# A change to a kernel

A Trainium2 kernel in Tile. Each change is traced through the code before it is run; then its result is given, and at the end why.

## The inputs

From the reference program:

~~~python
kernel_name = 'mk_gnn_preln_d1_gnn_r8_0cdbfd'
_drawn_inputs = setup_inputs
def setup_inputs(seed: int=0):
    np.random.seed(seed)
    _w = jnp.asarray
    def _rec_inputs():
        import jax
        import jax.numpy as jnp
        _gk = jax.random.key(seed)
        x = -0.0008691 + 1 * jax.random.normal(jax.random.fold_in(_gk, 1), (6250, 128), jnp.float32)
        _s = jax.random.randint(jax.random.fold_in(_gk, 2), (100000,), 0, 6250, jnp.int32)
        _d = jax.random.randint(jax.random.fold_in(_gk, 3), (100000,), 0, 6250, jnp.int32)
        _loop = jnp.arange(6250, dtype=jnp.int32)
        src = jnp.concatenate([_s, _d, _loop])
        dst = jnp.concatenate([_d, _s, _loop])
        _o = jnp.argsort(dst, stable=True)
        src = src[_o]
        dst = dst[_o]
        return (x, src, dst)
    x, src, dst = _rec_inputs()
    def _L0_gnn_setup():
        import jax, jax.numpy as jnp
        import numpy as np
        N_NODES = 1250
        N_EDGES = 80000
        IN_CH = 128
        OUT_CH = 128
        key = jax.random.key(seed)
        k1, k2, k3, k4 = jax.random.split(key, 4)
        x = jax.random.normal(k1, (N_NODES, IN_CH), dtype=jnp.float32)
        edge_index = jax.random.randint(k2, (2, N_EDGES), 0, N_NODES, dtype=jnp.int64)
        bound = 1.0 / np.sqrt(2 * IN_CH)
        W = jax.random.uniform(k3, (OUT_CH, 2 * IN_CH), dtype=jnp.float32, minval=-bound, maxval=bound)
        b = jax.random.uniform(k4, (OUT_CH,), dtype=jnp.float32, minval=-bound, maxval=bound)
        return {'x': x, 'W': W, 'b': b, 'edge_index': edge_index}
    _L0_gnn_all = _L0_gnn_setup()
    _L0_gnn_in = {k: v for k, v in _L0_gnn_all.items() if k in ('W', 'b')}
    del _L0_gnn_all
    return {'x': x, 'src': src, 'dst': dst, 'L0_gnn_W': _L0_gnn_in['W'], 'L0_gnn_b': _L0_gnn_in['b']}
def setup_inputs(seed=0):
    import zlib
    import numpy as np
    out = dict(_drawn_inputs(seed))
    spreads = {}
    factors = {}
    for name, (base, spread) in spreads.items():
        noise = np.random.default_rng([zlib.crc32(name.encode()), seed]).standard_normal(out[name].shape)
        drawn = base * np.exp(spread * noise) if base else spread * noise
        out[name] = jnp.asarray(drawn.astype(out[name].dtype))
    for name, factor in factors.items():
        out[name] = (out[name] * factor).astype(out[name].dtype)
    return out
~~~

## The kernel

This version passes the check below. Parts that the changes do not touch are left out, as marked.

~~~python
import math
from contextlib import ExitStack
import concourse.bass as bass
import concourse.tile as tile
from concourse import mybir
from concourse.masks import make_identity
F32 = mybir.dt.float32
F32R = mybir.dt.float32r
F16 = mybir.dt.float16
BF16 = mybir.dt.bfloat16
I32 = mybir.dt.int32
I16 = mybir.dt.int16
# ... lines 13 to 16 left out
P = 128
FMAX = float.fromhex("0x1.fffffep+127")
FMAXR = float.fromhex("0x1.ffep+127")
VMAX = 1.0e30
WMAX = 1.0e30
EPS = 1e-5
MAGIC = 12582912.0
L = 125
LD = 49
WIN = 1792
# ... lines 27 to 36 stand in the diff
TL = 10
UL = 6
MID = 62
SQ = 64
WN = 14
PB = 12
DB = PB + 13
def divisor_near(n, target, most):
    return min((d for d in range(1, most + 1) if n % d == 0), key=lambda d: abs(d - target))
def gnn_kernel(tc, x, src, dst, W, b, out):
    nc = tc.nc
    N, C = x.shape
    E = src.shape[0]
    Q = N // L
# ... lines 51 to 65 stand in the diff
    T_ = nc.tensor
    S_ = nc.sync
    NPAD = P * LD
    def at(ap, offset, pattern):
        return bass.AP(tensor=ap.tensor, offset=ap.offset + offset, ap=pattern)
    def gather(o, table, idx):
        G_.indirect_dma_start(out=o, out_offset=None, in_=table,
                              in_offset=bass.IndirectOffsetOnAxis(ap=idx, axis=0))
    def iota(o, pattern, base, mult):
        G_.iota(o, pattern=pattern, base=base, channel_multiplier=mult, allow_small_or_imprecise_dtypes=True)
    with ExitStack() as ctx:
        const = ctx.enter_context(tc.tile_pool(name="const", bufs=1))
        dram = ctx.enter_context(tc.tile_pool(name="dram", bufs=1, space=DRAM))
# ... lines 79 to 81 left out
        M = dram.tile([P * (GR + 2), C], F32, name="M")
        M_v = M.rearrange("(k p) c -> p k c", p=P)
        bad = const.tile([1, 1], I32, name="bad")
        ident = const.tile([P, P], F32, name="ident")
# ... lines 86 to 88 left out
        with ExitStack() as body:
            body.enter_context(tc.manual_schedule())
            keep = body.enter_context(tc.tile_pool(name="keep", bufs=1))
            identb = keep.tile([P, P], BF16, name="identb")
# ... lines 93 to 95 left out
            X = keep.tile([P, Q * C], F32, name="X")
# ... lines 97 to 100 left out
            TQ, TD, TV = (T3[:, i] for i in range(3))
            Vb = [keep.tile([P, 512], F16, name=f"Vb{i}") for i in range(2)]
            zero = keep.tile([P, 512], BF16, name="zero")
            ridx = keep.tile([P, GR], I32, name="ridx")
            slim = keep.tile([P, GR], F32, name="slim")
            lane_dl = keep.tile([P, NS], I32, name="lane_dl")
            badc = keep.tile([P, 32], F32, name="badc")
            ones = keep.tile([P, P], F32, name="ones")
            nbias = keep.tile([P, LD + 1], F32, name="nbias")
            ends = keep.tile([P, LD + 1], F32, name="ends")
# ... lines 111 to 114 left out
            over_ = keep.tile([P, 1], F32, name="over_")
            mend_i = keep.tile([P, 1], I32, name="mend_i")
            mend = keep.tile([P, C], F32, name="mend")
            none = keep.tile([P, C], F32, name="none")
            state = {"gathered": 0, "ran": 0, "prev": None}
            def ring(i):
                s = i % GB * U * C
                return X[:, s:s + U * C].rearrange("p (u c) -> p u c", c=C)
# ... lines 123 to 129 stand in the diff
                k = state["ran"]
                state["ran"] = k + 1
                i, j = divmod(k, U)
                G = ring(i)
                if state["prev"] is not None:
                    V.scalar_tensor_tensor(G[:, j], state["prev"], slim[:, k:k + 1], G[:, j],
                                           op0=ALU.min, op1=ALU.max)
                state["prev"] = G[:, j]
# ... lines 138 to 145 stand in the diff
                ps_t = pre.enter_context(tc.tile_pool(name="ps_t", bufs=2, space=PSUM))
                ps_m = pre.enter_context(tc.tile_pool(name="ps_m", bufs=2, space=PSUM))
                dup_ = ps_d.tile([P, 2048], F32, name="dup")
                dup = dup_[:, :WIN]
                idle = dup_[:, WIN:]
                win0 = T3.rearrange("p t b s -> p (t b s)").bitcast(I32)[:, :2 * HWIN]
                for c0 in (0, HWIN):
                    e = S_ if c0 == 0 else A_
                    for p0, p1, o in ((1, 113, STEP - HWIN), (113, P - 1, 113 * STEP - HWIN), (0, 1, 0),
                                      (P - 1, P, E - 2 * HWIN)):
                        e.dma_start(win0[p0:p1, c0:c0 + HWIN], at(dst, o + c0, [[STEP, p1 - p0], [1, HWIN]]))
# ... lines 157 to 161 left out
                xs = X[:L].rearrange("l (q c) -> l q c", c=C)
                def load_x(q0):
                    for e, (p0, p1) in zip((S_, S_), PARTS):
                        e.dma_start(xs[p0:p1, q0:q0 + GQ], x_l[p0:p1, q0:q0 + GQ])
                load_x(0)
                S_.dma_start(w_sb, W)
                for r in (0, 32):
                    S_.dma_start(bsrc[r:r + 1], at(b, 0, [[C, 1], [1, C]]))
# ... lines 170 to 173 left out
                G_.affine_select(out=startc, in_=startc, compare_op=ALU.not_equal, fill=float(HWIN), base=0,
                                 pattern=[[1, 1]], channel_multiplier=1)
                G_.affine_select(out=startc, in_=startc, compare_op=ALU.not_equal, fill=float(E - HWIN), base=1 - P,
                                 pattern=[[1, 1]], channel_multiplier=1)
# ... lines 178 to 185 left out
                G_.affine_select(out=wrow, in_=wrow, compare_op=ALU.is_ge, fill=-2.0, base=SQ - 1,
                                 pattern=[[0, L + 1]], channel_multiplier=-1)
                G_.memset(wmask, 0.0)
                for step_, base in ((1, 0), (1, SQ)):
                    G_.affine_select(out=wmask, in_=wmask, compare_op=ALU.not_equal, fill=1.0, base=base,
                                     pattern=[[step_, Q]], channel_multiplier=-1)
# ... lines 192 to 207 left out
                KA = pool.tile([P, 64 + WIN], I16, name="KA")
                KB = pool.tile([P, 64 + WIN], I16, name="KB")
                dlc_ = pool.tile([P, 64 + WIN + 2], BF16, name="dlc_")
                dlc = dlc_[:, 64:64 + WIN]
                V.memset(badc, 0.0)
# ... lines 213 to 224 left out
                for v in Vb:
                    V.memset(v, 0.0)
                    V.memset(v[32:64], 1.0)
                def make_sel(q0, q1):
                    V.tensor_tensor(Sel[:, q0:q1],
                                    wmask[:, q0:q1].rearrange("k (q o) -> k q o", o=1).to_broadcast([P, q1 - q0, L + 1]),
                                    wrow.rearrange("k (o m) -> k o m", o=1).to_broadcast([P, q1 - q0, L + 1]), ALU.mult)
                make_sel(0, 30)
                warm = pool.tile([P, 1], F32, name="warm")
                A_.activation(warm, nthr2, AF.Sign)
                sums = pool.tile([P, 2], F32, name="sums")
                begin = pool.tile([P, 1], F32, name="begin")
                begin_i = pool.tile([P, 1], I32, name="begin_i")
                eq = [T3[:, i].rearrange("p l b -> p (l b)") for i in range(3)]
                junk = [t[:, 64:].bitcast(BF16) for t in (KA, KB)]
                for i in range(2):
                    A_.activation(junk[i][:, :HWIN], win0[:, i * HWIN:i * HWIN + HWIN], AF.Sign, scale=2.0, bias=nthr2,
                                  accum_out=sums[:, i:i + 1])
                A_.activation(mrow16[:, 0], mrow[:, 0], AF.Square, bias=half)
                A_.activation(mrow[:, 1], mrow[:, 0], AF.Square, scale=2.0, bias=half)
                V.scalar_tensor_tensor(begin, sums[:, 0:1], -0.5, startc, op0=ALU.mult, op1=ALU.add)
                V.scalar_tensor_tensor(begin, sums[:, 1:2], -0.5, begin, op0=ALU.mult, op1=ALU.add)
                V.tensor_scalar_min(begin, begin, float(E - WIN))
                V.tensor_copy(begin_i, begin)
                swin = pool.tile([P, WIN + 8], I32, name="swin")
                pk = pool.tile([P, OV + WIN], I32, name="pk")
                dwin = pk[:, OV:]
                big_ = pool.tile([P, OV + WIN], F32, name="big")
                big = big_[:, :WIN]
                gather(swin[:, :WIN], src.rearrange("(e o) -> e o", o=1), begin_i[:, 0:1])
                gather(dwin, dst.rearrange("(e o) -> e o", o=1), begin_i[:, 0:1])
# ... lines 256 to 259 left out
                def moments(q0, q1):
                    for q in range(q0, q1):
# ... lines 262 to 282 left out
                T_.transpose(p[:, :C], w_sb[:, C:], ident)
                T_.transpose(p[:, C:2 * C], w12, ident)
                A_.copy(wT, p[:, :2 * C])
                moments(0, GQ)
                scales(0, GQ)()
                V.tensor_copy(identb, ident)
                neg = pool.tile([P, P], BF16, name="neg")
                V.tensor_scalar_mul(neg, identb, -100.0)
                negb = pool.tile([P, P], BF16, name="negb")
                V.tensor_scalar_mul(negb, identb, -1.0)
                for r in range(2):
                    S_.dma_start(Bp[L:L + 1, r].bitcast(F32), at(frow, r * C, [list(frow.ap[0]), [0, Q], [1, C]]))
                S_.dma_start(M_v[:, 0], none)
                V.tensor_copy(IQ, row[:, 0, :Q].rearrange("p (q o) -> p q o", o=1).to_broadcast([P, Q, NBLK]))
                V.tensor_copy(IL, row[:, 1, :LD].rearrange("p (q o) -> p q o", o=1).to_broadcast([P, LD, NBLK]))
                for i in range(NBLK):
                    V.tensor_scalar_add(IW[:, :, i], row[:, 1, :WN], float(near[i]))
                V.tensor_scalar(nbias, row[:, 0], -2.0, -1.0, op0=ALU.mult, op1=ALU.add)
                for j, w_ in enumerate((swin, dwin)):
                    S_.dma_start(SC[j:j + 1], w_[:1, :1])
                for q0 in range(GQ, Q, GQ):
                    load_x(q0)
                kk = pool.tile([P, NS], F32, name="kk")
# ... lines 306 to 313 stand in the diff
                pos_h = pool.tile([P, 1], F32, name="pos_h")
                obias = pool.tile([P, 1], F32, name="obias")
                G_.memset(pos_h, 0.5)
                G_.memset(obias, -100.5)
                cnt_x = pool.tile([P, 1], F32, name="cnt_x")
                dpad = pool.tile([P, 1], F32, name="dpad")
                body_m = pool.tile([P, 1], F32, name="body_m")
                for t_, all_, last in ((cnt_x, 2 * LD - WIN, 2 * (LASTD + 1) - WIN), (dpad, LD + 1, LD + 2), (body_m, 1, 0)):
                    G_.memset(t_, float(all_))
                    G_.affine_select(out=t_, in_=t_, compare_op=ALU.not_equal, fill=float(last), base=1 - P,
                                     pattern=[[1, 1]], channel_multiplier=1)
                S_.dma_start(at(Bt, N * C, [[C, NPAD - N], [1, C]]), zero[:NPAD - N, :2 * C].bitcast(F32))
                fl = pool.tile([P, 2 * NBLK], F32, name="fl")
                fin_ = big[:, :2 * C]
                def finite(t, n_, m_, c):
                    for v, op, o in ((VMAX, ALU.is_lt, badc[:m_, c:c + 1]), (-VMAX, ALU.is_gt, badc[:m_, c + 1:c + 2])):
                        V.tensor_scalar(fin_[:m_, :n_], t, v, None, op0=op, op1=ALU.add, accum_out=o)
                        V.tensor_scalar(o, o, -1.0, float(n_), op0=ALU.mult, op1=ALU.add)
                def found():
                    V.tensor_tensor(fl[:, :1], sums[:, :1], sums[:, 1:], ALU.add)
                    V.tensor_tensor(fl[:, :1], fl[:, :1], fl[:, :1], ALU.mult)
                    V.tensor_scalar(fl[:, :1], fl[:, :1], float((2 * HWIN - 1) ** 2), None, op0=ALU.is_ge)
                    V.scalar_tensor_tensor(badc[:, 8:9], lane, 1.0, fl[:, :1], op0=ALU.is_ge, op1=ALU.mult)
# ... lines 337 to 341 left out
                def apart():
                    V.tensor_copy(bs[:, :P], spread.pop("p")[:1, :P])
                    V.tensor_tensor(bs[:, P:2 * P - 1], bs[:, 1:P], bs[:, :P - 1], ALU.subtract)
                    V.tensor_scalar(bs[:, 2 * P:3 * P - 1], bs[:, P:2 * P - 1], float(WIN), None, op0=ALU.is_ge, op1=ALU.add,
                                    accum_out=badc[:1, 9:10])
# ... lines 347 to 353 left out
                NP_ = Q // 2
                steps = [dict() for _ in range(NP_)]
                stage = acc[:L, :4 * GQ * C].rearrange("l (g q c) -> l g q c", g=4, c=C)
# ... lines 357 to 360 left out
                def turn(k):
                    pt = ps_t.tile([P, 2, P], F32, name="pt")
                    for j in range(2):
                        T_.transpose(pt[:, j, :L], hs[k % 2][:, j], ident[:L, :L])
                    A_.copy(hT[k % 2][:, :, :L], pt[:, :, :L])
                def where(k):
                    g, o = divmod(2 * k, GQ)
                    return g % 2, o
                def product(k):
                    pm = steps[k]["pm"] = ps_m.tile([P, 2, 2 * C], F32, name="pm")
                    T_.matmul(pm[:L], bsel, brow.rearrange("k (o c) -> k o c", o=1).to_broadcast([P, 2, 2 * C]),
                              start=True, stop=False)
                    for j in range(2):
                        T_.matmul(pm[:L, j], hT[k % 2][:, j, :L], wT, start=False, stop=j == 1)
                    if k + 1 < NP_:
                        scaled(k + 1)
                    g, o = where(k)
                    A_.copy(Bp[:L, 0, 2 * k:2 * k + 2], pm[:L, :, :C])
                    A_.copy(stage[:, g, o:o + 2], pm[:L, :, :C])
                def add_x(q0):
                    G_.dma_start(out=XA_l[:, q0:q0 + GQ], in_=x_l[:, q0:q0 + GQ], accum_op=ALU.add)
                def remainder(k):
                    pm = steps[k].pop("pm")
                    g, o = where(k)
                    T_.matmul(pm[:L, :, :C], negI[:L, :L], Bp[:L, 0, 2 * k:2 * k + 2], start=False, stop=True,
# ... lines 386 to 400 stand in the diff
                scaled(0)
                ln(2)
                vm = pool.tile([P, WIN], BF16, name="vm")
                q16 = pool.tile([P, WIN], BF16, name="q16")
                q2 = eq[2].bitcast(I16)
                d16 = pool.tile([P, WIN], I16, name="d16")
                s16 = pool.tile([P, WIN], I16, name="s16")
                sq = swin[:, :WIN]
                A_.activation(big, sq, AF.Identity, scale=1.0 / Q, bias=kbias)
                A_.activation(s16, sq, AF.Identity, bias=nthr)
                V.tensor_scalar(d16, dwin, nthr, None, op0=ALU.add)
                V.tensor_scalar(dlc, d16, 0.0, float(LD + 1), op0=ALU.max, op1=ALU.min)
                dlc64 = eq[0].bitcast(I16)
                lq = eq[1].bitcast(I16)
                V.tensor_scalar(dlc64, dlc, 64.0, None, op0=ALU.mult)
                V.tensor_scalar(vm, big, MAGIC, -(MAGIC + L), op0=ALU.add, op1=ALU.add)
                V.tensor_scalar(lq, vm, float(-Q), None, op0=ALU.mult)
                V.tensor_tensor(q2, s16, lq, ALU.add)
                V.tensor_tensor(KA[:, 64:], dlc64, q2, ALU.add)
                ln(2)
                A_.activation(big, sq, AF.Copy, scale=float(1 << PB))
                ln(2)
                V.tensor_copy(dlc_[:, 64 + WIN:64 + WIN + 1], dpad)
                V.tensor_scalar(q16, q2, nthr, float(-Q * L), op0=ALU.subtract, op1=ALU.add)
                ticks = {"n": 0}
                def keep_on(n, first=False):
                    for i in range(n):
                        T_.matmul(idle, identb, zero[:, :256], start=first and i == 0, stop=True, skip_group_check=True)
# ... lines 429 to 456 left out
                def far():
                    e = count(identb, last=True)
                    V.tensor_tensor(e, dlc, dlc_[:, 64 - SH - 1:64 - SH - 1 + WIN], ALU.is_equal)
                    flush(1)
                def outside(v):
                    e = count(neg)
                    V.tensor_scalar(e, dlc, v, None, op0=ALU.is_equal)
                    flush(1)
                def mine():
                    V.tensor_tensor(own, dlc, s16, ALU.is_equal)
                    def mm():
                        for c0 in range(0, WIN, 512):
                            c1 = min(c0 + 512, WIN)
                            T_.matmul(dup[:, c0:c1], neg, own[:, c0:c1], start=False, stop=False)
                    queue.append(mm)
                    flush(1)
                among = {i: [] for i in range(SH + 1)}
                among[5] += [lambda: A_.copy(KB[:, 64:], KA[:, 63:63 + WIN])]
                among[10] += [mine]
                among[12] += [lambda: outside(0.0), lambda: outside(float(LD + 1))]
                among[15] += [lambda: V.scalar_tensor_tensor(dwin, dlc, float(1 << DB), big, op0=ALU.mult, op1=ALU.add)]
                among[4] += [sel_rows]
                later = {}
                for q0, at_ in ((GQ, (1, 2, 3, 5)), (2 * GQ, (8, 10, 11, 13)), (3 * GQ, (17, 19, 20, 22)),
                                (4 * GQ, (26, 28, 29, 31))):
                    among[at_[0]].append(lambda a=q0: moments(a, a + GQ // 2))
# ... lines 483 to 489 stand in the diff
                    for f in among[i]:
                        f()
# ... lines 492 to 501 stand in the diff
                less = junk[0]
                for i in range(2):
# ... lines 504 to 536 stand in the diff
                    s = 1 << i
                    parts = ((0, OV + WIN - s),)
# ... lines 539 to 550 stand in the diff
                    for j in range(NBLK):
                        T_.matmul(pt[:, :, j], s[:, j * P:(j + 1) * P], identb[:, h0:h1], start=True, stop=True)
                    A_.copy(t[:, h0:h1], pt)
                own_n = pool.tile([P, 4], F32, name="own_n")
                def own_last(j):
                    c0, c1 = j * 512, min(j * 512 + 512, WIN)
                    n = c1 - c0
                    p = ps_m.tile([P, 512], F32, name="pm")
                    T_.matmul(p[:, :n], identb, dlc[:, c0:c1], start=True, stop=False)
                    T_.matmul(p[:, :n], negb, dlc_[:, 65 + c0:65 + c1], start=False, stop=False)
# ... lines 561 to 605 stand in the diff
                make_sel(40, Q)
                for r in range(2):
                    S_.dma_start(Sel[KROW + r:KROW + r + 1],
                                 at(mrow16, r * (L + 1), [list(mrow16.ap[0]), [0, Q], [1, L + 1]]))
                tick(8)
                spread_begin()
                finite(w_sb, 2 * C, P, 18)
                finite(bsrc[:1], C, 1, 20)
# ... lines 614 to 621 stand in the diff
                dl_b = dlc.rearrange("p (b s) -> p b s", s=P)
                V.tensor_tensor(fl[:, :NBLK], dl_b[:, :, 0], IW[:, 0], ALU.is_lt)
                V.tensor_scalar_min(fl[:, NBLK:], dl_b[:, :, P - 1], float(LD))
                V.tensor_tensor(fl[:, NBLK:], fl[:, NBLK:], IW[:, WN - 1], ALU.is_gt)
                V.tensor_reduce(badc[:, 7:8], fl, axis=mybir.AxisListType.X, op=ALU.add)
                V.tensor_tensor(badc[:, 7:8], badc[:, 7:8], body_m, ALU.mult)
                for v, op, o in ((VMAX, ALU.is_lt, badc[:L, 16:17]), (-VMAX, ALU.is_gt, badc[:L, 17:18])):
                    V.tensor_scalar(fin_[:L, :Q], mv[:, :, 1], v, None, op0=op, op1=ALU.add, accum_out=o)
                    V.tensor_scalar(o, o, -1.0, float(Q), op0=ALU.mult, op1=ALU.add)
# ... lines 631 to 633 left out
                V.tensor_copy(sdl_f, sdl[:, :1])
                V.tensor_scalar(mask[:, :GR], sdl, sdl_f, None, op0=ALU.is_equal, op1=ALU.add, accum_out=heads[:, :1])
                V.scalar_tensor_tensor(heads[:, 1:], heads[:, :1], float(P), lane, op0=ALU.mult, op1=ALU.add)
                p = ps_m.tile([P, 512], F32, name="pm")
                T_.matmul(p[:P - 1, :1], ident[:, 1:], heads[:, 1:], start=True, stop=True)
                V.tensor_scalar(badc[:, 5:6], heads[:, :1], float(MENDK), None, op0=ALU.is_gt)
                V.memset(mend_i, 0)
                V.tensor_copy(mend_i[:P - 1], p[:P - 1, :1])
                S_.dma_start(bb, at(b, 0, [[0, L], [1, C]]))
            with ExitStack() as main:
# ... lines 644 to 701 left out
                def square(t):
# ... lines 703 to 705 left out
                    for j in range(2):
                        src_ = pv[SQ * j:SQ * j + Q, :, j]
                        k0, k1 = SQ * j, SQ * j + Q
# ... lines 709 to 724 left out
                fill = {"most": 6}
# ... lines 726 to 765 left out
                wait, early = 3, 12
                def get_rows(limit):
                    n = 0
                    while to_get and n < limit and state["ran"] >= min(to_get[0][1] + U, GR):
                        d, k1 = to_get.pop(0)
                        gather(R[:, d], M[:(k1 + 1) * P, :], last_e[:, d:d + 1])
                        n += 1
                def more_rows(to):
                    n = 0
                    while len(between) > fill["most"]:
                        between.pop(0)()
                    while True:
                        if state["gathered"] < NG and state["ran"] > (state["gathered"] - GB + 1) * U:
                            gather_group()
                            get_rows(2)
                            if state["gathered"] == MENDK // U + GB + 2:
                                gather(mend, M[:(MENDK + 1) * P, :], mend_i[:, 0:1])
                            continue
                        if state["ran"] < min(to, GR, state["gathered"] * U):
                            if n and between:
                                between.pop(0)()
                            stream_step()
                            n += 1
                            continue
                        break
                counted = two.tile([P, max(NS // 2, 5 * LD + 1)], F32, name="counted", bufs=1)
# ... lines 792 to 807 stand in the diff
                    V.tensor_scalar(last_e, idx, lane, None, op0=ALU.add)
                def judge():
                    z = ps_z.tile([P, 512], F32, name="z")
                    T_.matmul(z[:1, :32], ones[:, :1], badc, start=True, stop=True)
                    bsum = two.tile([1, 1], F32, name="bsum", bufs=1)
                    V.tensor_reduce(bsum, z[:1, :32], axis=mybir.AxisListType.X, op=ALU.add)
                    V.tensor_copy(bad, bsum)
                more_rows(10)
                for k, (t, i) in enumerate(pairs):
# ... lines 817 to 824 left out
                    for j in range(2):
                        for e in range(2):
                            T_.matmul(ps[:, j, :n], Bp[:, e, i + j], oh[j][:, :n], start=e == 0, stop=e == 1)
                    a = acc2[:, :, :n]
                    if i == 0:
                        o = acc[:, c0:c0 + n].rearrange("c (o n) -> c o n", o=1).to_broadcast([P, 2, n])
# ... lines 831 to 833 left out
                    more_rows(GR * (k + 1 - wait) // (len(pairs) - wait - early))
# ... lines 835 to 837 left out
                    if t in (1, 2):
                        c = (t - 1) * (Q // 2) + i // 2
                        A_.activation(counted.bitcast(BF16)[:, :NS], lane_dl, AF.Sign, scale=2.0, bias=nbias[:, c:c + 1],
                                      accum_out=ends[:, c:c + 1])
# ... lines 842 to 844 left out
                        judge()
                more_rows(GR)
                get_rows(LD)
                xa = X[:, :LD * C].rearrange("p (d c) -> p d c", c=C)
                for d0, d1 in ((0, LASTD), (LASTD, LD)):
                    for p0, p1 in ((0, 112), (112, P if d0 == 0 else P - 1)):
                        S_.dma_start(xa[p0:p1, d0:d1], at(XA, (p0 * LD + d0) * C, [[LD * C, p1 - p0], [1, (d1 - d0) * C]]))
# ... lines 852 to 859 stand in the diff
                    for j in range(m):
                        T_.transpose(p[:, j], acc_v[:, d0 + j], ident)
                    r = R[:, d0:d1]
                    V.tensor_tensor(r, r, p[:, :m], ALU.max)
                    V.tensor_tensor(r[:pl], r[:pl], xa[:pl, d0:d1], ALU.add)
                    for e, p0, p1 in ((S_, 0, 112), (A_, 112, pl)):
                        e.dma_start(at(out, (p0 * LD + d0) * C, [[LD * C, p1 - p0], [1, m * C]]), r[p0:p1])
        EB = divisor_near(E, P, P)
        beyond = nc.values_load(bad[0:1, 0:1], min_val=0, max_val=1 << 24)
        with tc.If(beyond > 0):
            with tc.tile_pool(name="any", bufs=1) as pool, tc.tile_pool(name="any2", bufs=2) as work, \
# ... lines 871 to 874 left out
                for n in range(Q):
# ... lines 876 to 878 left out
                    T_.transpose(p[:, :L], t, ident[:L, :L])
                    V.tensor_copy(BT[:, n * L:(n + 1) * L], p[:, :L])
                sd = pool.tile([1, 2, EB], I32, name="sd")
                with tc.For_i(0, E // EB, 1) as i:
                    nc.sync.dma_start(sd[:, 0], src.rearrange("(i e) -> i e", e=EB)[bass.ds(i, 1), :])
                    nc.sync.dma_start(sd[:, 1], dst.rearrange("(i e) -> i e", e=EB)[bass.ds(i, 1), :])
                    for e in range(EB):
                        s, d = (nc.values_load(sd[0:1, a, e:e + 1], engines=[mybir.EngineType.DVE],
                                               min_val=0, max_val=N - 1) for a in range(2))
                        to = best[:, bass.ds(d, 1)]
# ... lines 889 to 918 left out
def kernel(**inputs):
# ... lines 920 to 924 left out
    for name in _INS:
        a = np.ascontiguousarray(inputs[name])
        arrays[f"in_{name}"] = a
        args.append(nc.dram_tensor(f"in_{name}", a.shape, mybir.dt.from_np(a.dtype), kind="ExternalInput").ap())
    args.append(nc.dram_tensor("out_x", inputs["x"].shape, F32, kind="ExternalOutput").ap())
# ... lines 930 to 933 left out
~~~

## The check

Each version is built for the chip and then run in the instruction-level simulator with its race detector on. The run must end, and the outputs must be finite and agree with the reference within bounds. A version can fail by a data race, a semaphore race, a deadlock, NaN or inf, wrong values, a read of memory that it has not written, or a refusal by the build. The simulator fills memory that was never written with NaN and refuses most reads of bytes that still belong to an earlier tile. Tile gives a tile its slot at its first write; tiles of one tag take their slots in the order in which the code first writes them, while other ready work may be reordered; a deadlock over slots is found when the kernel is built.

## Change 1, to the kernel above

~~~diff
--- before.py
+++ after.py
@@ -27,10 +27,10 @@
 NBLK = WIN // P
 HWIN = 1024
 SH = 41
-NS = 560
+NS = 556
 ST = 576
 OV = 136
-GR = 424
+GR = 420
 MENDK = 64
 U = 8
 GB = 6
@@ -51,15 +51,20 @@
     assert C == P and Q * L == N and Q <= 50 and P * LD >= N and E >= 2 * HWIN and N < 1 << DB - PB
     KROW = 50
     GQ = 10
-    NG = GR // U
-    assert GR % U == 0 and NS == GR + OV and 2 * (WIN + OV) <= 1 << PB
+    NG = -(-GR // U)
+    assert NS == GR + OV and 2 * (WIN + OV) <= 1 << PB
     STEP = round(E * LD / N)
     LASTD = N - (P - 1) * LD
     PARTS = ((0, 112), (112, L))
     deg = E / N
     near = [min(max(round((P * i + P / 2) / deg - WN / 2), 0), LD - WN) for i in range(NBLK)]
-    DPARTS = ((0, 4, 172), (4, 8, 208), (8, 12, 236), (12, 16, 264), (16, 20, 300), (20, 24, 336), (24, 28, 368), (28, 32, 400),
-              (32, LD, GR + 1))
+    OWN0 = 17
+    DPARTS = ((OWN0, 20, 206), (20, 24, 243), (24, 28, 280), (28, 32, 315), (32, 36, 353), (36, 40, 371), (40, 44, 404),
+              (44, LD, GR + 1), (0, OWN0, GR + 1))
+    EP = 6
+    EW = GB * U
+    SETS = (WIN - EW - (1 << EP)) // (2 << EP) + 1
+    assert EW + (1 << EP) <= 2 << EP and SETS <= 16 and WIN % (2 << EP) == 0
     V = nc.vector
     G_ = nc.gpsimd
     A_ = nc.scalar
@@ -123,7 +128,7 @@
             def gather_group():
                 i = state["gathered"]
                 state["gathered"] = i + 1
-                for j in range(U):
+                for j in range(min(U, GR - i * U)):
                     k = i * U + j
                     gather(ring(i)[:, j], Bt[:, :], ridx[:, k:k + 1])
             def stream_step():
@@ -138,8 +143,8 @@
                 if k == GR - 1:
                     V.tensor_tensor(mend, mend, G[:, j], ALU.max)
                     S_.dma_start(M_v[:, GR + 1], mend)
-                if j == U - 1:
-                    S_.dma_start(M_v[:, 1 + i * U:1 + i * U + U], G)
+                if j == U - 1 or k == GR - 1:
+                    S_.dma_start(M_v[:, 1 + i * U:2 + k], G[:, :j + 1])
             with ExitStack() as pre:
                 pool = pre.enter_context(tc.tile_pool(name="pre", bufs=1))
                 ps_d = pre.enter_context(tc.tile_pool(name="ps_d", bufs=1, space=PSUM))
@@ -306,8 +311,18 @@
                 iota(kk, [[1, NS]], 1, 0)
                 pads = pool.tile([P, OV], F32, name="pads")
                 iota(pads, [[2, OV]], 0, 0)
-                rows = pool.tile([1, 3, P + 2], F32, name="rows")
-                G_.memset(rows, 0.0)
+                tri = pool.tile([P, P], F32, name="tri")
+                G_.affine_select(out=tri, in_=ones, compare_op=ALU.is_ge, fill=0.0, base=0, pattern=[[1, P]],
+                                 channel_multiplier=-1)
+                level = pool.tile([P, P], F32, name="level")
+                G_.memset(level, float(WIN - 2 * GR))
+                below = pool.tile([P, P], BF16, name="below")
+                G_.memset(below, 0.0)
+                G_.affine_select(out=below, in_=below, compare_op=ALU.is_ge, fill=-4194304.0, base=1, pattern=[[1, P]],
+                                 channel_multiplier=-1)
+                flow = pool.tile([P, P], F32, name="flow")
+                rlim = pool.tile([P, 1], F32, name="rlim")
+                G_.memset(rlim, float(OV))
                 first = pool.tile([P, OV], I32, name="first")
                 G_.memset(first, 0)
                 tick_ = pool.tile([P, 32], BF16, name="tick")
@@ -386,15 +401,20 @@
                               skip_group_check=True)
                     A_.copy(stage[:, 2 + g, o:o + 2], pm[:L, :, C:])
                     A_.copy(Bp[:L, 1, 2 * k:2 * k + 2], pm[:L, :, :C])
-                    if o + 2 == GQ:
-                        q0 = 2 * k + 2 - GQ
+                    q0 = 2 * k - o
+                    o0 = GQ - 4 if q0 + GQ == Q and o + 2 == GQ else 0
+                    if o + 2 == GQ or q0 + GQ == Q and o + 2 == GQ - 4:
                         for to, j in ((Bt_l, g), (XA_l, 2 + g)):
                             for p0, p1 in PARTS:
-                                S_.dma_start(to[p0:p1, q0:q0 + GQ], stage[p0:p1, j])
+                                S_.dma_start(to[p0:p1, q0 + o0:q0 + o + 2], stage[p0:p1, j, o0:o + 2])
                         if q0 + GQ < Q:
                             add_x(q0)
-                micro = [f for k in range(NP_) for f in (lambda k=k: turn(k), lambda k=k: product(k),
-                                                         lambda k=k: remainder(k))]
+                micro = [lambda: turn(0)]
+                for k in range(NP_):
+                    micro.append(lambda k=k: product(k))
+                    if k + 1 < NP_:
+                        micro.append(lambda k=k: turn(k + 1))
+                    micro.append(lambda k=k: remainder(k))
                 def ln(n):
                     for _ in range(min(n, len(micro))):
                         micro.pop(0)()
@@ -483,7 +503,7 @@
                     among[at_[1]].append(lambda a=q0: moments(a + GQ // 2, a + GQ))
                     among[at_[2]].append(lambda a=q0: later.__setitem__(a, scales(a, a + GQ)))
                     among[at_[3]].append(lambda a=q0: later[a]())
-                for i in range(1, 35):
+                for i in range(1, 41):
                     among[i].append(lambda: ln(1))
                 for i, lag in enumerate(lags):
                     shift(lag, i == 0)
@@ -492,10 +512,10 @@
                 far()
                 flush(0)
                 u = swin
-                u_mid = pool.tile([P, 1], F32, name="u_mid")
                 offs = pool.tile([P, 2], F32, name="offs")
                 listed = pool.tile([P, 2], F32, name="listed")
                 nres = pool.tile([P, 1], F32, name="nres")
+                top = pool.tile([P, 2], F32, name="top")
                 sgn = eq[0]
                 HW = WIN // 2
                 val = s16.bitcast(BF16)
@@ -504,33 +524,29 @@
                     a = i * HW
                     A_.activation(sgn[:, a:a + HW], dup[:, a:a + HW], AF.Sign, scale=-1.0, bias=pos_h,
                                   accum_out=listed[:, i:i + 1])
+                make_sel(30, 40)
+                V.tensor_scalar(flow, level, listed[:, :1], listed[:, 1:], op0=ALU.subtract, op1=ALU.subtract)
                 p = ps_m.tile([P, 512], F32, name="pm")
-                for i in range(2):
-                    T_.matmul(p[:1, :P], listed[:, i:i + 1], ident, start=i == 0, stop=i == 1)
-                keep_on(6)
-                make_sel(30, 40)
-                V.scalar_tensor_tensor(val, dup, 0.0, vm, op0=ALU.is_equal, op1=ALU.mult)
-                V.tensor_scalar(rows[:, 0, :P], p[:1, :P], -0.5, 0.5 * WIN - GR, op0=ALU.mult, op1=ALU.add)
-                V.tensor_tensor_scan(rows[:, 1, 2:], rows[:, 0, :P], rows[:, 2, :P], 0.0, op0=ALU.add, op1=ALU.max)
+                T_.matmul(p[:, :P], identb, below, start=True, stop=False)
+                T_.matmul(p[:, :P], flow, tri, start=False, stop=True)
+                T_.matmul(p[:, P:P + 1], tri, flow[:, :1], start=True, stop=True)
+                V.tensor_reduce(top[:, :1], p[:, :P], axis=mybir.AxisListType.X, op=ALU.max)
+                V.scalar_tensor_tensor(top[:, 1:], p[:, P:P + 1], top[:, :1], flow[:, :1], op0=ALU.subtract,
+                                       op1=ALU.subtract)
+                V.tensor_scalar(offs[:, :1], top[:, 1:], -1.0, 0.0, op0=ALU.mult, op1=ALU.max)
                 del p
+                V.tensor_copy(u[:, :1], offs[:, :1])
+                V.tensor_tensor_scan(u[:, 1:1 + WIN], sgn[:, :WIN], ones[:, :1].to_broadcast([P, WIN]), offs[:, :1],
+                                     op0=ALU.add, op1=ALU.add)
+                V.tensor_scalar(offs[:, 1:], offs[:, :1], -1.0, 2.0 * OV, op0=ALU.mult, op1=ALU.add)
+                V.tensor_scalar(pk[:, :OV], pads, offs[:, 1:], 0.0, op0=ALU.subtract, op1=ALU.max)
                 ln(2)
                 p = ps_m.tile([P, 512], F32, name="pm")
-                T_.matmul(p[:, :1], rows[:, 1, 1:P + 1], ones[:1, :1], start=True, stop=True)
-                V.tensor_tensor(less[:, 1:], d16[:, 1:], d16[:, :WIN - 1], ALU.is_lt)
-                V.memset(less[:, :1], 0.0)
-                V.tensor_copy(over_, p[:, :1])
+                T_.matmul(p[:P - 1, :1], ident[:, 1:], offs[:, :1], start=True, stop=True)
+                V.tensor_scalar(rlim[:P - 1], p[:P - 1, :1], -0.5, float(OV), op0=ALU.mult, op1=ALU.add)
                 del p
+                V.tensor_scalar_mul(over_, offs[:, 1:], 0.5)
                 ln(6)
-                V.tensor_scalar(offs[:, :1], over_, -2.0, 2.0 * OV, op0=ALU.mult, op1=ALU.add)
-                V.tensor_scalar_mul(offs[:, 1:], over_, 2.0)
-                V.tensor_copy(u[:, :1], offs[:, :1])
-                for a in (0, HW):
-                    if a:
-                        V.tensor_copy(u_mid, u[:, HW:HW + 1])
-                    V.tensor_tensor_scan(u[:, 1 + a:1 + a + HW], sgn[:, a:a + HW], ones[:, :1].to_broadcast([P, HW]),
-                                         u_mid if a else offs[:, :1], op0=ALU.add, op1=ALU.add)
-                    if not a:
-                        V.tensor_scalar(pk[:, :OV], pads, offs[:, 1:], 0.0, op0=ALU.subtract, op1=ALU.max)
                 V.tensor_tensor(dwin, dwin, u[:, :WIN], ALU.bitwise_or)
                 mask = big_.bitcast(I32)
                 def pass_(i, done):
@@ -539,12 +555,34 @@
                     if s == 512:
                         parts = ((0, NS), (1024, min(1024 + NS, OV + WIN - s)))
                     elif s == 1024:
-                        parts = ((GR, NS), (0, GR))
+                        parts = ((0, OV), (OV, NS))
                     for a, z in parts:
                         V.tensor_scalar(mask[:, a:z], pk[:, a + s:z + s], 2 << i, None, op0=ALU.bitwise_and)
                         V.copy_predicated(pk[:, a:z], mask[:, a:z], pk[:, a + s:z + s])
-                        if a == GR:
+                        if z == OV:
                             done()
+                def early():
+                    s2 = 2 << EP
+                    blocks = pk[:, OV:].rearrange("p (m r) -> p m r", r=s2)
+                    F, FM = (swin[:, j * 16 * EW:(j + 1) * 16 * EW].rearrange("p (m w) -> p m w", w=EW) for j in range(2))
+                    V.memset(mend_i, 0)
+                    gather(mend, M[:P, :], mend_i[:, 0:1])
+                    V.tensor_scalar(F[:, :SETS], blocks[:, :SETS, :EW], 0, None, op0=ALU.bitwise_or)
+                    src_ = blocks[:, :SETS, s2 // 2:s2 // 2 + EW]
+                    V.tensor_scalar(FM[:, :SETS], src_, 2 << EP, None, op0=ALU.bitwise_and)
+                    V.copy_predicated(F[:, :SETS], FM[:, :SETS], src_)
+                    d = 1
+                    while d < SETS:
+                        n = len(range(0, SETS - d, 2 * d))
+                        f, m = (t.rearrange("p (a b) w -> p a b w", b=2 * d) for t in (F, FM))
+                        V.tensor_scalar(m[:, :n, 0], f[:, :n, d], 4 * d << EP, None, op0=ALU.bitwise_and)
+                        V.copy_predicated(f[:, :n, 0], m[:, :n, 0], f[:, :n, d])
+                        d *= 2
+                    V.tensor_scalar(ridx[:, :EW], F[:, 0], PB, (1 << DB - PB) - 1, op0=ALU.logical_shift_right,
+                                    op1=ALU.bitwise_and)
+                    for _ in range(GB):
+                        gather_group()
+                    V.scalar_tensor_tensor(val, dup, 0.0, vm, op0=ALU.is_equal, op1=ALU.mult)
                 def turned(s, t, h):
                     h0, h1 = h * 32, h * 32 + 32
                     pt = ps_t.tile([P, 32, NBLK], F32, name="ptb", tag="pt")
@@ -561,45 +599,46 @@
                     T_.matmul(p[:, :n], neg, own[:, c0:c1], start=False, stop=True)
                     A_.activation(junk[1][:, c0:c1], p[:, :n], AF.Sign, scale=-1.0, bias=obias, accum_out=own_n[:, j:j + 1])
                 rest = {i: [] for i in range(12)}
-                for i in range(8):
-                    rest[i].append(lambda i=i: ln(4 if i < 7 else len(micro)))
+                for i in range(5):
+                    rest[i].append(lambda i=i: ln(4 if i < 4 else len(micro)))
                 for h in range(4):
-                    rest[3 + h].append(lambda h=h: turned(q16, TQ, h))
-                    rest[4 + h].append(lambda h=h: turned(dlc, TD, h))
-                    rest[5 + h].append(lambda h=h: turned(val, TV, h))
+                    rest[4 + h].append(lambda h=h: turned(q16, TQ, h))
+                    rest[5 + h].append(lambda h=h: turned(dlc, TD, h))
+                    rest[7 + h].append(lambda h=h: turned(val, TV, h))
                 for i, j in ((6, 0), (7, 1), (8, 2), (8, 3)):
                     rest[i].append(lambda j=j: own_last(j))
-                rest[8].append(lambda: A_.activation(junk[1], less, AF.Copy, accum_out=badc[:, 0:1]))
-                for i in (7, 8, 9, 10):
+                for i in (5, 6, 7, 8, 9, 10):
                     rest[i].append(lambda: tick(8))
                 def hand_over():
-                    for p0, p1 in ((1, 113), (113, P)):
-                        S_.dma_start(first[p0:p1], pk[p0 - 1:p1 - 1, GR:GR + OV])
+                    for p0, p1 in ((0, 112), (112, P - 1)):
+                        S_.dma_start(first[p0:p1], pk[p0 + 1:p1 + 1, :OV])
                 for i in range(11):
+                    if i == EP:
+                        early()
                     pass_(i, hand_over)
                     for f in rest[i]:
                         f()
+                add_x(Q - GQ)
                 V.tensor_tensor(nres, listed[:, :1], listed[:, 1:], ALU.add)
                 V.tensor_scalar(nres, nres, -0.5, 0.5 * WIN, op0=ALU.mult, op1=ALU.add)
                 V.tensor_tensor(nres, nres, over_, ALU.add)
                 tail_ = mask[:, :NS]
                 V.tensor_scalar(tail_, kk, nres, float(63 << DB), op0=ALU.is_gt, op1=ALU.mult)
                 V.tensor_tensor(tail_, pk[:, :NS], tail_, ALU.bitwise_or)
-                part = pk[:, :GR]
+                part = pk[:, OV:NS]
                 V.tensor_scalar(lane_dl, tail_, DB, None, op0=ALU.logical_shift_right)
                 moved = u[:, :OV]
                 V.tensor_scalar(moved, kk[:, :OV], over_, None, op0=ALU.is_le)
                 V.scalar_tensor_tensor(lane_dl[:, :OV], moved, 0.0, lane_dl[:, :OV], op0=ALU.is_equal, op1=ALU.mult)
                 tick(8)
-                V.copy_predicated(part[:, :OV], moved, first)
-                V.tensor_scalar(ridx, part, PB, (1 << DB - PB) - 1, op0=ALU.logical_shift_right, op1=ALU.bitwise_and)
-                for _ in range(GB):
-                    gather_group()
-                add_x(Q - GQ)
+                V.tensor_scalar(moved, kk[:, :OV], rlim, None, op0=ALU.is_gt)
+                V.copy_predicated(part[:, GR - OV:], moved, first)
+                V.tensor_scalar(ridx[:, EW:], part[:, EW:], PB, (1 << DB - PB) - 1, op0=ALU.logical_shift_right,
+                                op1=ALU.bitwise_and)
                 sdl = u[:, OV:GR + OV]
-                V.copy_predicated(tail_[:, :OV], moved, first)
-                V.tensor_scalar(sdl, tail_[:, :GR], DB, None, op0=ALU.logical_shift_right)
-                V.scalar_tensor_tensor(sdl[:, :OV], moved, 64.0, sdl[:, :OV], op0=ALU.mult, op1=ALU.add)
+                V.copy_predicated(tail_[:, GR:], moved, first)
+                V.tensor_scalar(sdl, tail_[:, OV:], DB, None, op0=ALU.logical_shift_right)
+                V.scalar_tensor_tensor(sdl[:, GR - OV:], moved, 64.0, sdl[:, GR - OV:], op0=ALU.mult, op1=ALU.add)
                 s = slim[:, 1:]
                 V.tensor_tensor(s, sdl[:, 1:], sdl[:, :GR - 1], ALU.is_equal)
                 V.tensor_scalar(s, s, -0.5, FMAX, op0=ALU.add, op1=ALU.mult)
@@ -614,8 +653,11 @@
                 found()
                 apart()
                 V.tensor_scalar(badc[:, 2:3], nres, float(NS), None, op0=ALU.is_gt)
-                V.tensor_scalar(badc[:1, 3:4], rows[:, 1, P + 1:P + 2], 0.0, None, op0=ALU.is_gt)
-                V.tensor_scalar(badc[:, 4:5], over_, float(OV), None, op0=ALU.is_gt)
+                V.tensor_scalar(badc[:1, 3:4], offs[:1, :1], 0.0, None, op0=ALU.is_gt)
+                V.tensor_scalar(badc[:, 4:5], over_, 0.0, None, op0=ALU.is_lt)
+                V.tensor_tensor(less[:, 1:], d16[:, 1:], d16[:, :WIN - 1], ALU.is_lt)
+                V.memset(less[:, :1], 0.0)
+                A_.activation(junk[1], less, AF.Copy, accum_out=badc[:, 0:1])
                 V.tensor_tensor(own_n[:, :2], own_n[:, :2], own_n[:, 2:], ALU.add)
                 V.tensor_tensor(own_n[:, :1], own_n[:, :1], own_n[:, 1:2], ALU.add)
                 V.tensor_tensor(badc[:, 6:7], own_n[:, :1], cnt_x, ALU.not_equal)
@@ -792,16 +834,18 @@
                 def find_ends():
                     e1 = counted[:, :LD + 1]
                     w = counted[:, LD + 1:5 * LD + 1].rearrange("p (j d) -> p j d", d=LD)
-                    V.tensor_scalar(e1, ends, -0.5, 0.5 * NS, op0=ALU.mult, op1=ALU.add)
-                    for j, (d0, d1, k1) in enumerate(DPARTS[:-1]):
-                        V.tensor_scalar(badc[:, 24 + j:25 + j], e1[:, d1:d1 + 1], float(k1), None, op0=ALU.is_gt)
+                    bound = GR - 1.0 / P
+                    V.tensor_scalar(e1, ends, -0.5, 0.5 * NS + bound - OV, op0=ALU.mult, op1=ALU.add)
+                    for j, (d0, d1, k1) in enumerate(DPARTS[:-2]):
+                        V.tensor_scalar(badc[:, 24 + j:25 + j], e1[:, d1:d1 + 1], k1 + bound, None, op0=ALU.is_gt)
+                    V.tensor_scalar(badc[:, 23:24], e1[:, OWN0:OWN0 + 1], bound, None, op0=ALU.is_lt)
                     has, late, cross, idx = (w[:, j] for j in range(4))
                     lo, hi = e1[:, :LD], e1[:, 1:]
                     V.tensor_tensor(has, hi, lo, ALU.is_gt)
-                    V.tensor_scalar(late, hi, float(GR), None, op0=ALU.is_gt)
-                    V.scalar_tensor_tensor(cross, lo, float(GR), late, op0=ALU.is_lt, op1=ALU.mult)
-                    V.scalar_tensor_tensor(idx, late, -(GR - 1.0 / P), hi, op0=ALU.mult, op1=ALU.add)
-                    V.tensor_scalar(hi, idx, -1.0, GR + 1.0, op0=ALU.mult, op1=ALU.add)
+                    V.tensor_scalar(late, hi, bound, None, op0=ALU.is_gt)
+                    V.scalar_tensor_tensor(cross, lo, bound, late, op0=ALU.is_lt, op1=ALU.mult)
+                    V.scalar_tensor_tensor(idx, late, -bound, hi, op0=ALU.mult, op1=ALU.add)
+                    V.tensor_scalar(hi, idx, -1.0, bound + 1.0, op0=ALU.mult, op1=ALU.add)
                     V.tensor_tensor(hi, hi, cross, ALU.mult)
                     V.tensor_tensor(idx, idx, hi, ALU.add)
                     V.scalar_tensor_tensor(idx, idx, float(P), has, op0=ALU.mult, op1=ALU.mult)
@@ -852,8 +896,9 @@
                 mid.close()
                 ps_f = main.enter_context(tc.tile_pool(name="ps_f", bufs=4, space=PSUM))
                 acc_v = acc[:, :P * LD].rearrange("c (p d) -> c d p", d=LD)
-                FS = (0, 4, 8, 12, 16, 20, 24, 27, 31, 35, 39, 43, 46, 49)
-                for d0, d1 in zip(FS, FS[1:]):
+                FS = (0, 4, 8, 12, 15, 17, 20, 24, 27, 31, 35, 39, 43, 46, 49)
+                FS = list(zip(FS, FS[1:]))
+                for d0, d1 in FS[5:] + FS[:5]:
                     m = d1 - d0
                     pl = P if d1 <= LASTD else P - 1
                     p = ps_f.tile([P, 4, P], F32, name="pf")
~~~

### Trace

1. Hunks in order.
 - Constants: NS 556, GR 420.
 - NG becomes a ceiling (53); new DPARTS with OWN0=17; EP=6, EW=48, SETS.
 - `gather_group` and `stream_step` get a ragged last group: X ring, ridx, M.
 - `rows` goes; `tri`, `level`, `below`, `flow`, `rlim` come (pool "pre").
 - `remainder` splits the last Bt/XA store; `micro` is reordered (tags pm, pt).
 - `ln(1)` runs for i to 40.
 - The overflow scan becomes matmuls into tag "pm"; u is one scan.
 - `pass_` parts change; `early` uses swin, pk, mend, ridx, X.
 - `rest` is shifted; `hand_over`, part, first and tail are reversed in direction.
 - badc checks move; `find_ends` uses `bound`; FS is reordered.

2. Ragged group. NG = ceil(420/8) = 53. Group 52 gathers min(8, 420-416)=4 columns, k=416..419, inside ridx[P,420]. The first group stores `M_v[:, 1+0:2+7]` from G[:, :8], 8 blocks. A middle one, i=25, stores 201:209. The last, at k=419, j=3, stores 417:421 from G[:, :4], 4 blocks. M has GR+2=422 blocks, and block 421 takes mend. `more_rows` caps at min(to, GR, gathered*U), so no step runs over columns 420..423. Shapes agree.

3. `micro`. Indices: turn0=0, product(k)=1+3k, turn(k+1)=2+3k, remainder(k)=3+3k; 75 entries as before. Does turn(k+1) come before its hs is made? product(k) calls `scaled(k + 1)` first, so no. Does scaled reach moments that are not ready? In the printed calls, three `ln(2)` precede the loop, so loop trip i runs index 5+i. scaled(5) is in product(4), index 13, i=8, with scales finished at i=5; scaled(10) is at i=23 against 13; scaled(15) at i=38 against 22; scaled(20), index 58, falls after the loop against 31. Lines 429 to 456 are left out, but product(k) keeps its old index.

4. Tag pm, two buffers. After the loop, 46 entries are done, ending at remainder(14), so no pm is open. The first p is written, read by top, and dropped. `ln(2)` writes pm15 and runs turn16; the second p is the other slot; `rlim` reads it; `ln(6)` starts with remainder(15), which closes pm15. Every slot wait is on an earlier reader, so no cycle appears.

5. Last group store. Q=50, GQ=10, q0=40. At o=4, o+2=6 stores q 40:46 from stage 0:6; at o=8, o0=6 stores 46:50 from stage 6:10. Together they cover 40:50. `add_x` still excludes this group there, and `add_x(Q - GQ)` runs after the passes, later than both stores in the code.

6. New overflow. sgn is +1 for dropped entries, so `listed` sums to WIN-2·nres and flow = WIN-2GR-listed = 2(nres-GR). tri keeps n-k>=0, so with lhsT flow (row k constant) p[m,n] is the prefix sum S[n], plus below[m,n], which is 0 for n>=m-1 and -2^22 otherwise. top0 = max over n>=m-1 of S[n]. Column P is S[m], so top1 = S[m]-top0-flow = S[m-1]-top0, and offs0 = max(0, -top1), twice the number sent to the lane before. Lane 0 has no n=-1, but the max with 0 covers it. That solves sent[p] = max(0, excess[p]+sent[p+1]).
 The second group's `start=True` in the same bank clears bits, not data (the Trainium skill's PSUM page), and the first group is already complete. -2^22 is exact in bf16, and the sums fit fp32. Each Vector instruction has one PSUM tensor input.

7. Who fills the new tiles? tri comes from `ones`, whose write is in left-out lines; level, below, rlim have G_ memsets; flow and top are written before use. rlim[127] stays OV. `ident[:, 1:]` gives offs of p+1 in rows 0..126, so rlim = OV - sent[p+1]. The new tiles total about 1.8 KB per partition against 1560 bytes for `rows`: small growth.

8. Compaction. over_ = OV - offs0/2, offs1 = 2·over_. The last pad has distance 2(OV-1-over_), and u[0]=2(OV-over_) continues the sequence by 2. The single scan writes u[:, 1:1793] in a tile of 1800. Kept rank r lands at over_+r. pass 10 does (0,136) then (136,556), reading 1024..1580; pass 9 updated 0..556 and 1024..1416, while positions past 1416 have no source below 1928. `done` fires only on z==136.

9. `early`. SETS=(1792-48-64)//128+1=14. F and FM use 1536 of swin's 1800 ints; u was consumed by the `bitwise_or` into dwin. The first merge tests 128, pass 6's bit. d=1: n=7, bit 256, shift 128. d=2: n=3, sets 0,4,8 take 2,6,10, bit 512. d=4: n=2, 0,8 take 4,12, bit 1024. d=8: n=1, bit 2048. Are sets 14 and 15 read unwritten? The highest read index is 13, so no. These are passes 6 to 10 restricted to positions OV..OV+47, and run before `pass_(6)`. The result equals part[:, :48], and received entries start at column 284, so the early columns are final.

10. Is X free and Bt complete when the gathers begin? `rest[4]` drains micro, and early is at i=6; the ring takes 6144 of X's 6400 columns after the last `scaled`. Bt stores, including the zero rows, precede in the code, with Tile tracking the DRAM tile. The dummy mend gather reads M[:P], written from `none`; index 0 is valid; mend is gathered again at gathered==16.

11. `val` is now written at i=6; turned(val) starts at rest[7]. dup, vm and s16 have no printed writer between. sgn shares T3[:,0] with TQ, whose first write is rest[4], after the scan. `less` moves later; KA is idle and d16 is unmodified in the printed lines.

12. Hand-over. first[p]=pk[p+1,:OV] for 0..126. Valid slots are those with kk > rlim, copied to part[:, 284:420] and tail_[:, 420:556], both 136 wide. moved is u[0:136], sdl is u[136:556]; they are disjoint. ridx[:, 48:] is written separately from what the early gathers read.

13. `find_ends`. e1 = count + bound - OV, bound = 420-1/128. Own: idx = count-OV, times P plus lane. Sent: (count+GR-OV)·P-1+lane, which is lane-1's block. Crossing: (GR+1)·P-1+lane, the mend row of lane-1, and mend holds the head of lane p. Values in units of 1/128 stay exact. badc 23 flags a sent node at 17 or beyond, so early DPARTS never need the neighbour's tail.

14. Row gathers. k1=206 needs group 25 (ran 208), and the guard asks 214; k1=404 needs 408, and the guard asks 412. FS breaks at 17 and 27 with m at most 4, and covers 0..49 once. The name `early` is rebound to 12 only after the last call. badc[:, 23:24] could share a column with a left-out check; that would affect only the fallback flag.

15. Forecast. No fault was found. The riskiest access is the early gather into X with ridx from F; `rest[i].append(lambda i=i: ln(4 if i < 4 else len(micro)))` closes it by finishing Bt and X before i=6. Remaining doubt lies in the left-out write of `ones` and in unseen builder checks. A pass is expected.

Verdict before the run: it passes the check (chance of passing: 80 in 100).

### Result

The version passed the check. It also gave the right result on a Trainium2 chip.

## Why change 1 passed

A near version read memory that it had not written, or went out of bounds:

~~~text
RuntimeError: Attempt to read data for sbuf tensor Sel_76 (id: 13) accessed memory that's partially uninitialized
~~~

From that version to this one:

~~~diff
--- before.py
+++ after.py
@@ -239,5 +239,4 @@
                 A_.activation(warm, nthr2, AF.Sign)
                 sums = pool.tile([P, 2], F32, name="sums")
-                G_.memset(mend_i, 0)
                 begin = pool.tile([P, 1], F32, name="begin")
                 begin_i = pool.tile([P, 1], I32, name="begin_i")
@@ -526,4 +525,5 @@
                     A_.activation(sgn[:, a:a + HW], dup[:, a:a + HW], AF.Sign, scale=-1.0, bias=pos_h,
                                   accum_out=listed[:, i:i + 1])
+                make_sel(30, 40)
                 V.tensor_scalar(flow, level, listed[:, :1], listed[:, 1:], op0=ALU.subtract, op1=ALU.subtract)
                 p = ps_m.tile([P, 512], F32, name="pm")
@@ -566,4 +566,6 @@
                     blocks = pk[:, OV:].rearrange("p (m r) -> p m r", r=s2)
                     F, FM = (swin[:, j * 16 * EW:(j + 1) * 16 * EW].rearrange("p (m w) -> p m w", w=EW) for j in range(2))
+                    V.memset(mend_i, 0)
+                    gather(mend, M[:P, :], mend_i[:, 0:1])
                     V.tensor_scalar(F[:, :SETS], blocks[:, :SETS, :EW], 0, None, op0=ALU.bitwise_or)
                     src_ = blocks[:, :SETS, s2 // 2:s2 // 2 + EW]
@@ -611,5 +613,4 @@
                     for p0, p1 in ((0, 112), (112, P - 1)):
                         S_.dma_start(first[p0:p1], pk[p0 + 1:p1 + 1, :OV])
-                gather(mend, M[:P, :], mend_i[:, 0:1])
                 for i in range(11):
                     if i == EP:
~~~

The change takes out the old block after the `Sign` activations. That block held `keep_on(6)` and `make_sel(30, 40)` amid the overflow arithmetic it replaces. `make_sel` fills `Sel[:, q0:q1]`, and three calls split the range: `make_sel(0, 30)`, `make_sel(30, 40)` and `make_sel(40, Q)` with Q at most 50. The selector part has nothing to do with overflow, so it could easily be lost in the rewrite. This version puts `make_sel(30, 40)` back just before `V.tensor_scalar(flow, level, ...)`, and the three ranges again cover 0 to Q without a gap.

The near version lacks that line, and its message names `Sel_76` as "partially uninitialized". The two later `S_.dma_start(Sel[KROW + r:KROW + r + 1], ...)` copies span all Q columns, but each writes one partition, 50 or 51. Among the printed writers, columns 30 to 39 therefore stay unwritten on the other 126 partitions. The reader of `Sel` is not printed; it is likely in the left-out part of the main stage. The message names the tile but not the columns.

The rule comes from the check's text and the message: a version can fail by a read of memory that it has not written, and here every byte of `Sel` that is read must have been written. On a chip the missing ten columns would hold whatever SBUF held before (not run).

The trace in hindsight. The forecast was right. No step decided the case on the real risk: the hunk list omits that `make_sel(30, 40)` is removed and put back, and no step counts the writers of `Sel`. The arithmetic of steps 6, 8 and 9 recounts correctly.

Step 3 is false at its end: "remainder(k)=3+3k; 75 entries" puts remainder(24) at 75, but no turn follows product(24), so it is at 74, the last of 75 entries. The indices used later stand.

The 46 entries after the loop rest on the left-out `lags`, and the fill of `ones` on left-out lines. The pass settles in the simulator that `ones` is written before use and that the builder accepts the new operands; the chip run gave the right result.

To carry over. When a rewrite replaces a block that also held one call of a tile filled range by range, such as `make_sel`, list all the calls that remain and check that their ranges still cover every column read.
